# Conditioned projection, then a Hadamard-quantized ternary feed-forward network with residual

A Trainium2 kernel in raw Bass, and a series of changes to it. Each change is traced through the code, then its result is given.

Sixteen tiles of two sample pairs each pass through a software pipeline in which projection, first quantization, up projection, Hadamard split and second quantization run at lags 0 to 4. SP loads `x_all` and `w_diag` and stores `out_sb`. Pool does the input butterflies and the squaring, the tensor engine does projection, Hadamard products, transposes and both matmuls, and the scalar and vector engines round, scale and evacuate PSUM. The raw weights are staged in the upper pairs of `x_all` and their ternary form in `tail`, so SP waits on `s_wtern` before it loads those pairs. Every hand-over is a counted semaphore.

## The reference

~~~python
import numpy as np
import jax
import jax.numpy as jnp
def _softmax(x, axis=-1):
    return jax.nn.softmax(x, axis=axis)
def _gelu(x):
    return jax.nn.gelu(x, approximate=True)
def _silu(x):
    return jax.nn.silu(x)
def _sigmoid(x):
    return jax.nn.sigmoid(x)
def _layernorm(x, axis=-1, eps=1e-05):
    m = jnp.mean(x, axis=axis, keepdims=True)
    v = jnp.var(x, axis=axis, keepdims=True)
    return (x - m) / jnp.sqrt(v + eps)
def _scatter_add(tgt, idx, src, axis=0):
    return tgt.at[idx].add(src)
def _segment_sum(src, seg, n):
    return jax.ops.segment_sum(src, seg, n)
kernel_name = 'mk_adaln_ffn_d1_seqx_r4_cd39a7'
def setup_inputs(seed: int=0):
    np.random.seed(seed)
    _w = jnp.asarray
    def _rec_inputs():
        import jax
        import jax.numpy as jnp
        _rk = jax.random.key(seed)
        x = -7.109e-05 + 0.9999 * jax.random.normal(jax.random.fold_in(_rk, 1), (64, 64, 512), jnp.float32)
        _lenS = 64 - jax.random.randint(jax.random.fold_in(_rk, 7), (64,), 0, max(1, 64 // 4) + 1, jnp.int32)
        _lenS2 = 64 - jax.random.randint(jax.random.fold_in(_rk, 8), (64,), 0, max(1, 64 // 4) + 1, jnp.int32)
        itok_B_1_198 = jax.random.randint(jax.random.fold_in(_rk, 11), (64,), 1, 199, jnp.int32)
        return (x, itok_B_1_198)
    x, itok_B_1_198 = _rec_inputs()
    def _L0_cond_setup():
        import jax, jax.numpy as jnp
        import numpy as np
        B, C, T = (128, 64, 512)
        S, D = (200, 64)
        key = jax.random.key(seed)
        k1, k2, k3 = jax.random.split(key, 3)
        x = jax.random.normal(k1, (B, C, T), dtype=jnp.float32)
        conditions = jax.random.randint(k2, (B,), 0, S, dtype=jnp.int64)
        weights = jax.random.normal(k3, (S, C, D), dtype=jnp.float32) / jnp.sqrt(jnp.float32(C))
        return {'x': x, 'conditions': conditions, 'weights': weights}
    _L0_cond_all = _L0_cond_setup()
    _L0_cond_in = {k: v for k, v in _L0_cond_all.items() if k in ('weights',)}
    del _L0_cond_all
    def _L0_ffn_setup():
        import jax, jax.numpy as jnp
        import numpy as np
        ACT_BITS = 8
        HIDDEN = 512
        INTERMEDIATE = 1024
        EPS = 1e-05
        def fwht(x):
            shape = x.shape
            n = shape[-1]
            x = x.reshape(-1, n)
            h = 1
            while h < n:
                x = x.reshape(-1, n // (2 * h), 2, h)
                a, b = (x[:, :, 0, :], x[:, :, 1, :])
                x = jnp.stack((a + b, a - b), axis=2).reshape(-1, n)
                h *= 2
            return (x * (1.0 / np.sqrt(n))).reshape(shape)
        def _ste(x, q):
            return x + jax.lax.stop_gradient(q - x)
        def act_quant(x, bits):
            qb = float(2 ** (bits - 1) - 1)
            scale = qb / jnp.clip(jnp.max(jnp.abs(x), axis=-1, keepdims=True), EPS, None)
            q = jnp.clip(jnp.round(x * scale), -qb, qb) / scale
            return _ste(x, q)
        def weight_quant(w):
            scale = jnp.clip(jnp.mean(jnp.abs(w)), EPS, None)
            q = jnp.clip(jnp.round(w / scale), -1.0, 1.0) * scale
            return _ste(w, q)
        def hbitlinear(x, w, bits):
            xq = act_quant(fwht(x), bits)
            wq = weight_quant(w)
            return jnp.einsum('bsd,fd->bsf', xq, wq)
        key = jax.random.key(seed)
        k1, k2, k3 = jax.random.split(key, 3)
        hidden_states = jax.random.normal(k1, (4, 1024, HIDDEN), dtype=jnp.float32)
        w_up = jax.random.normal(k2, (INTERMEDIATE, HIDDEN), dtype=jnp.float32) * 0.02
        w_down = jax.random.normal(k3, (HIDDEN, INTERMEDIATE), dtype=jnp.float32) * 0.02
        return {'hidden_states': hidden_states, 'w_up': w_up, 'w_down': w_down}
    _L0_ffn_all = _L0_ffn_setup()
    _L0_ffn_in = {k: v for k, v in _L0_ffn_all.items() if k in ('w_up', 'w_down')}
    del _L0_ffn_all
    return {'x': x, 'itok_B_1_198': itok_B_1_198, 'L0_cond_weights': _L0_cond_in['weights'], 'L0_ffn_w_up': _L0_ffn_in['w_up'], 'L0_ffn_w_down': _L0_ffn_in['w_down']}
def reference(x, itok_B_1_198, L0_cond_weights, L0_ffn_w_up, L0_ffn_w_down):
    import jax
    import jax.numpy as jnp
    def _L0_cond_ref(x, conditions, weights):
        import jax, jax.numpy as jnp
        import numpy as np
        B, C, T = (128, 64, 512)
        S, D = (200, 64)
        w = weights[conditions]
        return jnp.einsum('bct,bcd->bdt', x, w)
    def _L0_ffn_ref(hidden_states, w_up, w_down):
        import jax, jax.numpy as jnp
        import numpy as np
        ACT_BITS = 8
        HIDDEN = 512
        INTERMEDIATE = 1024
        EPS = 1e-05
        def fwht(x):
            shape = x.shape
            n = shape[-1]
            x = x.reshape(-1, n)
            h = 1
            while h < n:
                x = x.reshape(-1, n // (2 * h), 2, h)
                a, b = (x[:, :, 0, :], x[:, :, 1, :])
                x = jnp.stack((a + b, a - b), axis=2).reshape(-1, n)
                h *= 2
            return (x * (1.0 / np.sqrt(n))).reshape(shape)
        def _ste(x, q):
            return x + jax.lax.stop_gradient(q - x)
        def act_quant(x, bits):
            qb = float(2 ** (bits - 1) - 1)
            scale = qb / jnp.clip(jnp.max(jnp.abs(x), axis=-1, keepdims=True), EPS, None)
            q = jnp.clip(jnp.round(x * scale), -qb, qb) / scale
            return _ste(x, q)
        def weight_quant(w):
            scale = jnp.clip(jnp.mean(jnp.abs(w)), EPS, None)
            q = jnp.clip(jnp.round(w / scale), -1.0, 1.0) * scale
            return _ste(w, q)
        def hbitlinear(x, w, bits):
            xq = act_quant(fwht(x), bits)
            wq = weight_quant(w)
            return jnp.einsum('bsd,fd->bsf', xq, wq)
        h = hbitlinear(hidden_states, w_up, ACT_BITS)
        h = jnp.square(jax.nn.relu(h))
        return hbitlinear(h, w_down, ACT_BITS)
    x = x + _L0_ffn_ref(_L0_cond_ref(x, itok_B_1_198, L0_cond_weights), L0_ffn_w_up, L0_ffn_w_down)
    return x
_drawn_inputs = setup_inputs
def setup_inputs(seed=0):
    import zlib
    import numpy as np
    out = dict(_drawn_inputs(seed))
    spreads = {}
    factors = {}
    for name, (base, spread) in spreads.items():
        noise = np.random.default_rng([zlib.crc32(name.encode()), seed]).standard_normal(out[name].shape)
        drawn = base * np.exp(spread * noise) if base else spread * noise
        out[name] = jnp.asarray(drawn.astype(out[name].dtype))
    for name, factor in factors.items():
        out[name] = (out[name] * factor).astype(out[name].dtype)
    return out
~~~

## The kernel

This version passes the check below.

~~~python
import numpy as np
import concourse.bass as bass
from concourse import mybir
from contextlib import ExitStack
FP32 = mybir.dt.float32
FP32R = mybir.dt.float32r
BF16 = mybir.dt.bfloat16
INT16 = mybir.dt.int16
INT32 = mybir.dt.int32
ALU = mybir.AluOpType
ACT = mybir.ActivationFunctionType
AX = mybir.AxisListType
P = 128
B, C, T = 64, 64, 512
F = 1024
PAIRS = B // 2
KP = 2
TOK = KP * P
TILES = PAIRS // KP
TC = T // P
FC = F // P
S_SETS = 200
EPS = 1e-5
QB = 127.0
NORM_T = float(np.float32(1.0 / np.sqrt(T)))
NORM_F = 1.0 / 32.0
BIAS16 = 16384
RINT = float(3 << 22) + BIAS16
LAG_B, LAG_C, LAG_M, LAG_D = 1, 2, 3, 4
STEPS = TILES + LAG_D
LOADED = 16 * 2 * KP
W_PAIRS = PAIRS - 24
def ffn_kernel(nc, x, cond, w_cond, w_up, w_down, had, out):
    x_v = x.rearrange("(j two) c t -> (two c) j t", two=2)
    out_v = out.rearrange("(j two) c t -> (two c) j t", two=2)
    w_up_v = w_up.rearrange("(a p) t -> p a t", p=P)
    w_down_v = w_down.rearrange("(q p) f -> p q f", p=P)
    ctx = ExitStack()
    with ctx:
        def sb(name, shape, dt):
            return ctx.enter_context(nc.sbuf_tensor(name, shape, dt))
        def pb(name, shape, dt):
            return ctx.enter_context(nc.psum_tensor(name, shape, dt))
        def sem(name):
            return ctx.enter_context(nc.semaphore(name))
        x_all = sb("x_all", [P, PAIRS, T], FP32)
        w_diag = sb("w_diag", [P, PAIRS, P], FP32)
        cond_sb = sb("cond_sb", [1, B], INT32)
        had_r = sb("had_r", [P, 2, 256], FP32R)
        ident = sb("ident", [P, P], BF16)
        ones = sb("ones", [P, P], FP32)
        w_upT = sb("w_upT", [P, TC, F], BF16)
        w_downT = sb("w_downT", [P, FC, T], BF16)
        x_half = sb("x_half", [P, KP, 2, 256], FP32)
        xb = [sb(f"xb{i}", [P, KP, TC, P], FP32) for i in range(2)]
        y_hi = [sb(f"y_hi{i}", [P, TC, TOK], FP32R) for i in range(2)]
        y_lo = [sb(f"y_lo{i}", [P, TC, TOK], FP32R) for i in range(2)]
        z_rint = [sb(f"z_rint{k}", [P, T], FP32) for k in range(KP)]
        zqT = [sb(f"zqT{i}", [P, TC, TOK], BF16) for i in range(2)]
        h_pos = [sb(f"h_pos{i}", [P, 2, TOK], FP32) for i in range(2)]
        g = [sb(f"g{i}", [P, FC, TOK], FP32) for i in range(2)]
        g2 = sb("g2", [P, 2, 4, TOK], FP32)
        p4 = [gi[:, :, :].rearrange("p (h l a) n -> p h l (a n)", h=2, l=2) for gi in g]
        p_hi = [sb(f"p_hi{i}", [P, FC, TOK], FP32R) for i in range(2)]
        p_lo = [sb(f"p_lo{i}", [P, FC, TOK], FP32R) for i in range(2)]
        u_rint = sb("u_rint", [P, F], FP32)
        tail = sb("tail", [P, KP * (T + F // 2)], FP32)
        out_sb = [tail[:, k * T:(k + 1) * T] for k in range(KP)]
        uqT = [tail[:, KP * T + k * (F // 2):KP * T + (k + 1) * (F // 2)].bitcast(BF16)
               .rearrange("p (m n) -> p m n", m=FC) for k in range(KP)]
        w_neg = x_all[:, W_PAIRS:W_PAIRS + 4, :].rearrange("p j t -> p (j t)").bitcast(BF16)
        w_raw = [x_all[:, W_PAIRS + 4 + 8 * i:W_PAIRS + 12 + 8 * i, :].rearrange("p j t -> p (j t)")
                 for i in range(2)]
        had_f = x_all[:, W_PAIRS + 20, :].rearrange("p (i n) -> p i n", i=2)
        w_tern = tail[:, :].bitcast(BF16)
        z_max = sb("z_max", [P, KP], FP32)
        z_abs = sb("z_abs", [P, KP], FP32)
        z_deq = sb("z_deq", [P, PAIRS], FP32)
        z_mul = sb("z_mul", [P, KP], FP32)
        z_up = sb("z_up", [P, KP], FP32)
        kappa = sb("kappa", [P, KP], FP32)
        u_max = sb("u_max", [P, KP], FP32)
        u_abs = sb("u_abs", [P, KP], FP32)
        u_rec = sb("u_rec", [P, KP], FP32)
        u_mul = sb("u_mul", [P, KP], FP32)
        u_deq = sb("u_deq", [P, KP], FP32)
        w_abs = sb("w_abs", [P, 2], FP32)
        w_scale = sb("w_scale", [P, 2], FP32)
        w_half = sb("w_half", [P, 2], FP32)
        w_nhalf = sb("w_nhalf", [P, 2], FP32)
        w_up_norm = sb("w_up_norm", [P, 1], FP32)
        w_down_q = sb("w_down_q", [P, 1], FP32)
        y_ps = pb("y_ps", [P, 2, TOK], FP32)
        z_ps = pb("z_ps", [P, T], FP32)
        t_ps = pb("t_ps", [P, FC, P], BF16)
        h_ps = [pb(f"h_ps{i}", [P, 2, TOK], FP32) for i in range(2)]
        u_ps = pb("u_ps", [P, F], FP32)
        o_ps = pb("o_ps", [P, T], FP32)
        tw_ps = [h[:, :, :].rearrange("p a n -> p (a n)").bitcast(BF16) for h in h_ps]
        s_cond = sem("cond_loaded")
        s_x = [sem(f"x_loaded{i}") for i in range(2)]
        s_wc = [sem(f"w_cond_loaded{i}") for i in range(2)]
        s_had = sem("had_loaded")
        s_wraw = [sem("w_up_loaded"), sem("w_down_loaded")]
        s_store = [sem(f"out_stored{k}") for k in range(KP)]
        s_zero = sem("w_diag_zeroed")
        s_const = sem("constants_ready")
        s_hr = sem("had_r_ready")
        s_wabs = sem("w_abs_ready")
        s_wsum = sem("w_sum_ready")
        s_wsc = sem("w_scale_step")
        s_wneg = sem("w_neg_ready")
        s_wtern = sem("w_tern_ready")
        s_wtp = sem("w_transposed")
        s_wT = sem("w_T_ready")
        s_xh = sem("x_half_ready")
        s_xb = sem("xb_ready")
        s_y = sem("y_ready")
        s_yhi = sem("y_hi_ready")
        s_ylo = sem("y_lo_ready")
        s_z = sem("z_ready")
        s_zmax = sem("z_max_ready")
        s_zdeq = sem("z_deq_ready")
        s_zkeep = sem("z_deq_kept")
        s_zmul = sem("z_mul_ready")
        s_zup = sem("z_up_ready")
        s_kap = sem("kappa_ready")
        s_zr = sem("z_rint_ready")
        s_zt = sem("z_transposed")
        s_zqT = sem("zqT_ready")
        s_h = sem("h_ready")
        s_hp = sem("h_pos_ready")
        s_g = sem("g_ready")
        s_g2 = sem("g2_ready")
        s_p4 = sem("p4_ready")
        s_phi = sem("p_hi_ready")
        s_plo = sem("p_lo_ready")
        s_u = sem("u_ready")
        s_umax = sem("u_max_ready")
        s_uabs = sem("u_abs_ready")
        s_urec = sem("u_rec_ready")
        s_umul = sem("u_mul_ready")
        s_udeq = sem("u_deq_ready")
        s_ur = sem("u_rint_ready")
        s_ut = sem("u_transposed")
        s_uqT = sem("uqT_ready")
        s_o = sem("o_ready")
        s_out = sem("out_ready")
        block = ctx.enter_context(nc.Block())
        def after(eng, semaphore, count):
            if isinstance(count, int) and count <= 0:
                return
            eng.wait_ge(semaphore, count)
        def tile_of(half, par, lag):
            q, r = divmod(par - lag, 2)
            return 2 * (half + q) + r, half + q, r
        def run_steps(eng, step, extra=None):
            first = LAG_D + 2
            for s in range(first):
                step(s // 2, s % 2, s)
                if extra:
                    extra(s)
            with eng.Fori(first // 2, TILES // 2) as half:
                step(half, 0, None)
                step(half, 1, None)
            for s in range(TILES, STEPS):
                step(s // 2, s % 2, s)
        def active(s, lag):
            return s is None or 0 <= s - lag < TILES
        @block.sync
        def _(sp):
            sp.dma_start(cond_sb[:, :], cond.rearrange("(o b) -> o b", o=1)).then_inc(s_cond, 16)
            sp.wait_ge(s_cond, 16)
            def load_tiles(half):
                for par in range(2):
                    pair = sp.snap((2 * half + par) * KP)
                    before = sp.snap(LOADED * half) if not isinstance(half, int) else LOADED * half
                    after(sp, s_x[par], before)
                    after(sp, s_wc[par], before)
                    sp.wait_ge(s_zero, 1)
                    sp.dma_start(x_all[:, bass.ds(pair, KP), :],
                                 x_v[:, bass.ds(pair, KP), :]).then_inc(s_x[par], LOADED)
                    for n in range(2 * KP):
                        row = sp.value_load(cond_sb[0:1, bass.ds(2 * pair + n, 1)],
                                            min_val=0, max_val=S_SETS - 1)
                        lo = C * (n % 2)
                        sp.dma_start(
                            w_diag[lo:lo + C, bass.ds(pair + n // 2, 1), lo:lo + C],
                            w_cond[bass.ds(row, 1), :, :].rearrange("s c d -> c s d"),
                        ).then_inc(s_wc[par], 16)
            split = W_PAIRS // (2 * KP)
            for half in range(split):
                load_tiles(half)
            sp.wait_ge(s_wtern, 2)
            with sp.Fori(split, TILES // 2) as half:
                load_tiles(half)
            with sp.Fori(0, TILES) as t:
                for k in range(KP):
                    pair = sp.snap(KP * t + k)
                    done = sp.snap(pair + 1)
                    sp.wait_ge(s_out, done)
                    sp.wait_ge(s_wtern, 2)
                    sp.dma_start(out_v[:, bass.ds(pair, 1), :],
                                 out_sb[k].rearrange("p (o t) -> p o t", o=1)).then_inc(s_store[k], 16)
            for k in range(KP):
                sp.wait_ge(s_store[k], 16 * TILES)
        @block.gpsimd
        def _(pool):
            nc.gpsimd.memset(w_diag[:, :, :], 0.0).then_inc(s_zero, 1)
            nc.gpsimd.memset(ones[:, :], 1.0).then_inc(s_const, 1)
            nc.gpsimd.memset(ident[:, :], 0.0).then_inc(s_const, 1)
            pool.wait_ge(s_const, 2)
            nc.gpsimd.affine_select(out=ident[:, :], in_=ident[:, :], compare_op=ALU.not_equal, fill=1.0,
                                    base=0, pattern=[[-1, P]], channel_multiplier=1).then_inc(s_const, 1)
            def x_butterflies(t, half, par):
                pool.wait_ge(s_x[par], LOADED * (half + 1))
                xt = x_all[:, bass.ds(t * KP, KP), :].rearrange("p j (h n) -> p j h n", h=2)
                after(pool, s_xb, 2 * t)
                for n, op in enumerate((ALU.add, ALU.subtract)):
                    nc.gpsimd.tensor_tensor(x_half[:, :, n, :], xt[:, :, 0, :], xt[:, :, 1, :], op).then_inc(s_xh, 1)
                pool.wait_ge(s_xh, 2 * t + 2)
                after(pool, s_y, 2 * t - 2)
                xh = x_half[:, :, :, :].rearrange("p j h (l n) -> p j h l n", l=2)
                xo = xb[par][:, :, :, :].rearrange("p j (h l) n -> p j h l n", l=2)
                for n, op in enumerate((ALU.add, ALU.subtract)):
                    nc.gpsimd.tensor_tensor(xo[:, :, :, n, :], xh[:, :, :, 0, :], xh[:, :, :, 1, :], op)\
                        .then_inc(s_xb, 1)
            def square(t, par, u):
                pool.wait_ge(s_hp, 4 * t + u + 1)
                if u == 0:
                    after(pool, s_plo, t - 1)
                r = h_pos[u % 2][:, :, :]
                nc.gpsimd.tensor_tensor(g[par][:, 2 * u:2 * u + 2, :], r, r, ALU.mult).then_inc(s_g, 1)
            def step(half, par, s):
                c, _, cp = tile_of(half, par, LAG_C)
                if active(s, LAG_C):
                    square(c, cp, 0)
                    square(c, cp, 1)
                a, ah, ap = tile_of(half, par, -1)
                if s is None or s + 1 < TILES:
                    x_butterflies(a, ah, ap)
                if active(s, LAG_C):
                    square(c, cp, 2)
                    square(c, cp, 3)
            x_butterflies(0, 0, 0)
            for s in range(LAG_D + 2):
                step(s // 2, s % 2, s)
            with pool.Fori((LAG_D + 2) // 2, TILES // 2 - 1) as half:
                step(half, 0, None)
                step(half, 1, None)
            for s in range(TILES - 2, STEPS):
                step(s // 2, s % 2, s)
        @block.scalar
        def _(act):
            act.dma_start(w_raw[0].rearrange("p (a n) -> p a n", a=FC), w_up_v).then_inc(s_wraw[0], 16)
            act.dma_start(had_f, had).then_inc(s_had, 16)
            act.dma_start(w_raw[1].rearrange("p (a n) -> p a n", a=TC), w_down_v).then_inc(s_wraw[1], 16)
            def weight_abs(n):
                act.wait_ge(s_wraw[n], 16)
                nc.scalar.activation(w_neg, w_raw[n], ACT.Abs,
                                     accum_out=w_abs[:, n:n + 1]).then_inc(s_wabs, 1)
            def step(half, par, s):
                a, _, ap = tile_of(half, par, 0)
                b, _, bp = tile_of(half, par, LAG_B)
                c, _, cp = tile_of(half, par, LAG_C)
                m, _, mp = tile_of(half, par, LAG_M)
                d, _, dp = tile_of(half, par, LAG_D)
                def quant_u(k):
                    n = KP * d + k
                    act.wait_ge(s_umul, n + 1)
                    after(act, s_ut, n)
                    nc.scalar.activation(u_rint[:, :], u_ps[:, :], ACT.Copy, scale=u_mul[:, k:k + 1],
                                         bias=RINT).then_inc(s_ur, 1)
                def quant_z(k):
                    n = KP * b + k
                    act.wait_ge(s_zmul, n + 1)
                    after(act, s_zt, n - 1)
                    nc.scalar.activation(z_rint[k][:, :], z_ps[:, :], ACT.Copy, scale=z_mul[:, k:k + 1],
                                         bias=RINT).then_inc(s_zr, 1)
                def y_high(h):
                    act.wait_ge(s_y, 2 * a + h + 1)
                    if h == 0:
                        after(act, s_z, KP * (a - 1))
                    nc.scalar.activation(y_hi[ap][:, 2 * h:2 * h + 2, :], y_ps[:, :, :], ACT.Copy).then_inc(s_yhi, 1)
                def relu(u):
                    n = 4 * c + u
                    act.wait_ge(s_h, n + 1)
                    after(act, s_g, n - 1)
                    nc.scalar.activation(h_pos[u % 2][:, :, :], h_ps[u % 2][:, :, :], ACT.Relu)\
                        .then_inc(s_hp, 1)
                def p_high():
                    act.wait_ge(s_p4, 2 * m + 2)
                    after(act, s_u, KP * (m - 1))
                    nc.scalar.activation(p_hi[mp][:, :, :], g[mp][:, :, :],
                                         ACT.Copy).then_inc(s_phi, 1)
                def z_evac(k):
                    n = KP * b + k
                    act.wait_ge(s_zt, n + 1)
                    if k == 0:
                        after(act, s_h, 4 * (b - 1))
                    nc.scalar.activation(zqT[bp][:, :, k * P:(k + 1) * P],
                                         t_ps[:, 0:TC, :].bitcast(INT16), ACT.Copy,
                                         bias=float(-BIAS16)).then_inc(s_zqT, 1)
                on_a, on_b, on_c, on_m, on_d = (active(s, lag) for lag in (0, LAG_B, LAG_C, LAG_M, LAG_D))
                if on_d:
                    quant_u(0)
                if on_a:
                    y_high(0)
                if on_c:
                    relu(0)
                if on_b:
                    quant_z(0)
                if on_d:
                    quant_u(1)
                if on_a:
                    y_high(1)
                if on_c:
                    relu(1)
                if on_b:
                    quant_z(1)
                if on_m:
                    p_high()
                if on_b:
                    z_evac(0)
                if on_c:
                    relu(2)
                    relu(3)
                if on_b:
                    z_evac(1)
            weight_abs(0)
            act.wait_ge(s_wabs, 1)
            weight_abs(1)
            run_steps(act, step)
        @block.tensor
        def _(pe):
            pe.wait_ge(s_const, 3)
            pe.wait_ge(s_hr, 1)
            def weight_transposes(n, u):
                pe.wait_ge(s_wtern, n + 1)
                after(pe, s_wT, 4 * n + u - 1)
                src = w_tern
                for i in range(8):
                    if n == 0:
                        at = i * T + u * P
                    else:
                        at = (i % TC) * F + (2 * u + i // TC) * P
                    mm = nc.tensor.transpose(tw_ps[u % 2][:, i * P:(i + 1) * P], src[:, at:at + P], ident[:, :])
                mm.then_inc(s_wtp, 1)
            def step(half, par, s):
                a, ah, ap = tile_of(half, par, 0)
                b, _, bp = tile_of(half, par, LAG_B)
                c, _, cp = tile_of(half, par, LAG_C)
                d, _, dp = tile_of(half, par, LAG_D)
                on_a, on_b, on_c, on_d = (active(s, lag) for lag in (0, LAG_B, LAG_C, LAG_D))
                def project(h):
                    if h == 0:
                        pe.wait_ge(s_xb, 2 * a + 2)
                        pe.wait_ge(s_wc[ap], LOADED * (ah + 1))
                    after(pe, s_ylo, 2 * a + h)
                    for l in range(2):
                        for j in range(KP):
                            mm = nc.tensor.matmul(y_ps[:, l, j * P:(j + 1) * P], xb[ap][:, j, 2 * h + l, :],
                                                  w_diag[:, bass.ds(a * KP + j, 1), :].rearrange("p o n -> p (o n)"),
                                                  start=True, stop=True)
                    mm.then_inc(s_y, 1)
                def had_z(k):
                    if k == 0:
                        pe.wait_ge(s_ylo, 2 * b + 2)
                    after(pe, s_zr, KP * b + k)
                    for q in range(TC):
                        for part in (y_hi, y_lo):
                            mm = nc.tensor.matmul(z_ps[:, q * P:(q + 1) * P], part[bp][:, q, k * P:(k + 1) * P],
                                                  had_r[:, 0, 0:P], start=(part is y_hi), stop=(part is y_lo))
                    mm.then_inc(s_z, 1)
                def turn_z(k):
                    pe.wait_ge(s_zr, KP * b + k + 1)
                    after(pe, s_zqT, KP * b + k)
                    if on_d:
                        pe.wait_ge(s_uqT, KP * d + KP)
                    elif s is not None and s > LAG_D:
                        pe.wait_ge(s_uqT, KP * TILES)
                    low = z_rint[k][:, :].bitcast(BF16).rearrange("p (n two) -> p n two", two=2)
                    for q in range(TC):
                        mm = nc.tensor.transpose(t_ps[:, q, :], low[:, q * P:(q + 1) * P, 0], ident[:, :])
                    mm.then_inc(s_zt, 1)
                def up(u):
                    if u == 0:
                        pe.wait_ge(s_zqT, KP * c + KP)
                    after(pe, s_hp, 4 * c + u - 1)
                    for i in range(2):
                        f = 2 * u + i
                        for q in range(TC):
                            mm = nc.tensor.matmul(h_ps[u % 2][:, i, :], w_upT[:, q, f * P:(f + 1) * P],
                                                  zqT[cp][:, q, :], start=(q == 0), stop=(q == TC - 1))
                    mm.then_inc(s_h, 1)
                def had_u(k):
                    if k == 0:
                        pe.wait_ge(s_plo, d + 1)
                    after(pe, s_ur, KP * d + k)
                    for blk in range(4):
                        for i in range(2):
                            for part in (p_hi, p_lo):
                                mm = nc.tensor.matmul(u_ps[:, blk * 256:(blk + 1) * 256],
                                                      part[dp][:, 2 * blk + i, k * P:(k + 1) * P], had_r[:, i, :],
                                                      start=(i == 0 and part is p_hi),
                                                      stop=(i == 1 and part is p_lo))
                    mm.then_inc(s_u, 1)
                def turn_u(k):
                    pe.wait_ge(s_ur, KP * d + k + 1)
                    after(pe, s_uqT, KP * d + k)
                    if on_b:
                        pe.wait_ge(s_zqT, KP * b)
                    else:
                        pe.wait_ge(s_zqT, KP * TILES)
                    low = u_rint[:, :].bitcast(BF16).rearrange("p (n two) -> p n two", two=2)
                    for m in range(FC):
                        mm = nc.tensor.transpose(t_ps[:, m, :], low[:, m * P:(m + 1) * P, 0], ident[:, :])
                    mm.then_inc(s_ut, 1)
                def down(k):
                    pe.wait_ge(s_uqT, KP * d + k + 1)
                    after(pe, s_out, KP * d + k)
                    for m in range(FC):
                        mm = nc.tensor.matmul(o_ps[:, :], uqT[k][:, m, :], w_downT[:, m, :],
                                              start=(m == 0), stop=(m == FC - 1))
                    mm.then_inc(s_o, 1)
                if s == LAG_D:
                    pe.wait_ge(s_wT, 8)
                if on_d:
                    had_u(0)
                if on_a:
                    project(0)
                if s == LAG_C:
                    pe.wait_ge(s_wT, 4)
                if on_c:
                    up(0)
                if on_b:
                    had_z(0)
                if on_d:
                    turn_u(0)
                    had_u(1)
                if on_a:
                    project(1)
                if on_c:
                    up(1)
                if on_b:
                    had_z(1)
                if on_d:
                    down(0)
                    turn_u(1)
                if on_b:
                    turn_z(0)
                if on_c:
                    up(2)
                    up(3)
                if on_b:
                    turn_z(1)
                if on_d:
                    down(1)
            def extra(s):
                if s == LAG_C - 1:
                    pe.wait_ge(s_wabs, 2)
                    nc.tensor.matmul(o_ps[:, 0:2], ones[:, :], w_abs[:, :], start=True, stop=True).then_inc(s_wsum, 1)
                    for u in range(4):
                        weight_transposes(0, u)
                if s == LAG_D - 1:
                    pe.wait_ge(s_hp, 8)
                    for u in range(4):
                        weight_transposes(1, u)
            run_steps(pe, step, extra)
        @block.vector
        def _(dve):
            dve.wait_ge(s_had, 16)
            nc.vector.tensor_copy(had_r[:, :, :], had_f).then_inc(s_hr, 1)
            def weight_scales():
                dve.wait_ge(s_wsum, 1)
                nc.vector.tensor_scalar(w_scale[:, :], o_ps[:, 0:2], 1.0 / (F * T), EPS, ALU.mult, ALU.max)\
                    .then_inc(s_wsc, 1)
                dve.wait_ge(s_wsc, 1)
                nc.vector.tensor_scalar(w_half[:, :], w_scale[:, :], 0.5, None, ALU.mult).then_inc(s_wsc, 1)
                nc.vector.tensor_scalar(w_nhalf[:, :], w_scale[:, :], -0.5, None, ALU.mult).then_inc(s_wsc, 1)
                nc.vector.tensor_scalar(w_up_norm[:, :], w_scale[:, 0:1], NORM_T, None, ALU.mult).then_inc(s_wsc, 1)
                nc.vector.tensor_scalar(w_down_q[:, :], w_scale[:, 1:2], NORM_F / QB, None, ALU.mult).then_inc(s_wsc, 1)
                dve.wait_ge(s_wsc, 5)
            def weight_ternary(n):
                raw = w_raw[n]
                after(dve, s_wtern, n)
                after(dve, s_wtp, 4 * n)
                nc.vector.tensor_scalar(w_neg, raw, w_nhalf[:, n:n + 1], None, ALU.is_lt).then_inc(s_wneg, 1)
                dve.wait_ge(s_wneg, n + 1)
                nc.vector.scalar_tensor_tensor(out=w_tern, in0=raw, scalar=w_half[:, n:n + 1],
                                               in1=w_neg, op0=ALU.is_gt, op1=ALU.subtract).then_inc(s_wtern, 1)
            def weight_evac(n, u):
                dve.wait_ge(s_wtp, 4 * n + u + 1)
                if n == 0:
                    dst = w_upT[:, u, :]
                else:
                    dst = w_downT[:, 2 * u:2 * u + 2, :].rearrange("p m t -> p (m t)")
                nc.vector.tensor_copy(dst, tw_ps[u % 2]).then_inc(s_wT, 1)
            def step(half, par, s):
                a, _, ap = tile_of(half, par, 0)
                b, bh, bp = tile_of(half, par, LAG_B)
                m, _, mp = tile_of(half, par, LAG_M)
                d, dh, dp = tile_of(half, par, LAG_D)
                def y_low(h):
                    dve.wait_ge(s_yhi, 2 * a + h + 1)
                    if h == 0:
                        after(dve, s_z, KP * (a - 1))
                    nc.vector.tensor_tensor(y_lo[ap][:, 2 * h:2 * h + 2, :], y_ps[:, :, :],
                                            y_hi[ap][:, 2 * h:2 * h + 2, :].bitcast(FP32), ALU.subtract)\
                        .then_inc(s_ylo, 1)
                def z_scale(k):
                    n = KP * b + k
                    dve.wait_ge(s_z, n + 1)
                    nc.vector.tensor_reduce(z_max[:, k:k + 1], z_ps[:, :], AX.X, ALU.max,
                                            apply_absolute_value=True).then_inc(s_zmax, 1)
                    dve.wait_ge(s_zmax, n + 1)
                    nc.vector.tensor_scalar(z_abs[:, k:k + 1], z_max[:, k:k + 1], EPS / NORM_T, 1.0 / QB, ALU.max, ALU.mult)\
                        .then_inc(s_zdeq, 1)
                    dve.wait_ge(s_zdeq, n + 1)
                    after(dve, s_zr, n - 1)
                    nc.vector.reciprocal(z_mul[:, k:k + 1], z_abs[:, k:k + 1]).then_inc(s_zmul, 1)
                    nc.vector.tensor_copy(z_deq[:, bass.ds(n, 1)], z_abs[:, k:k + 1]).then_inc(s_zkeep, 1)
                def token_kappa():
                    dve.wait_ge(s_zkeep, KP * d + KP)
                    nc.vector.tensor_scalar(z_up[:, :], z_deq[:, bass.ds(KP * d, KP)], w_up_norm[:, 0:1], None,
                                            ALU.mult).then_inc(s_zup, 1)
                    dve.wait_ge(s_zup, d + 1)
                    nc.vector.tensor_tensor(kappa[:, :], z_up[:, :], z_up[:, :], ALU.mult).then_inc(s_kap, 1)
                def u_scale(k):
                    n = KP * d + k
                    i = slice(k, k + 1)
                    dve.wait_ge(s_u, n + 1)
                    nc.vector.tensor_reduce(u_max[:, i], u_ps[:, :], AX.X, ALU.max,
                                            apply_absolute_value=True).then_inc(s_umax, 1)
                    dve.wait_ge(s_umax, n + 1)
                    dve.wait_ge(s_kap, d + 1)
                    nc.vector.tensor_scalar(u_abs[:, i], u_max[:, i], kappa[:, i], EPS / NORM_F, ALU.mult, ALU.max)\
                        .then_inc(s_uabs, 1)
                    dve.wait_ge(s_uabs, n + 1)
                    nc.vector.reciprocal(u_rec[:, i], u_abs[:, i]).then_inc(s_urec, 1)
                    nc.vector.tensor_scalar(u_deq[:, i], u_abs[:, i], w_down_q[:, 0:1], None, ALU.mult)\
                        .then_inc(s_udeq, 1)
                    dve.wait_ge(s_urec, n + 1)
                    after(dve, s_ur, n - 1)
                    nc.vector.tensor_scalar(u_mul[:, i], u_rec[:, i], kappa[:, i], QB, ALU.mult, ALU.mult)\
                        .then_inc(s_umul, 1)
                def g_outer():
                    dve.wait_ge(s_g, 4 * m + 4)
                    after(dve, s_p4, 2 * m)
                    for n, op in enumerate((ALU.add, ALU.subtract)):
                        nc.vector.tensor_tensor(g2[:, n, :, :], g[mp][:, 0:4, :], g[mp][:, 4:8, :], op)\
                            .then_inc(s_g2, 1)
                def g_inner():
                    dve.wait_ge(s_g2, 2 * m + 2)
                    for n, op in enumerate((ALU.add, ALU.subtract)):
                        nc.vector.tensor_tensor(p4[mp][:, :, n, :],
                                                g2[:, :, 0:2, :].rearrange("p h a n -> p h (a n)"),
                                                g2[:, :, 2:4, :].rearrange("p h a n -> p h (a n)"), op)\
                            .then_inc(s_p4, 1)
                def p_low():
                    dve.wait_ge(s_phi, m + 1)
                    after(dve, s_u, KP * (m - 1))
                    nc.vector.tensor_tensor(p_lo[mp][:, :, :], g[mp][:, :, :],
                                            p_hi[mp][:, :, :].bitcast(FP32), ALU.subtract).then_inc(s_plo, 1)
                def u_evac(k):
                    n = KP * d + k
                    dve.wait_ge(s_ut, n + 1)
                    after(dve, s_o, n - 1)
                    nc.vector.tensor_scalar(uqT[k][:, :, :], t_ps[:, :, :].bitcast(INT16), float(-BIAS16), None,
                                            ALU.add).then_inc(s_uqT, 1)
                def residual(k):
                    n = KP * d + k
                    dve.wait_ge(s_o, n + 1)
                    dve.wait_ge(s_udeq, n + 1)
                    after(dve, s_store[k], 16 * d)
                    nc.vector.scalar_tensor_tensor(
                        out=out_sb[k], in0=o_ps[:, :], scalar=u_deq[:, k:k + 1],
                        in1=x_all[:, bass.ds(n, 1), :].rearrange("p o t -> p (o t)"),
                        op0=ALU.mult, op1=ALU.add).then_inc(s_out, 1)
                on_a, on_b, on_m, on_d = (active(s, lag) for lag in (0, LAG_B, LAG_M, LAG_D))
                if on_m:
                    g_outer()
                if on_d:
                    token_kappa()
                    u_scale(0)
                if on_m:
                    g_inner()
                if on_a:
                    y_low(0)
                if on_b:
                    z_scale(0)
                if on_d:
                    u_evac(0)
                    u_scale(1)
                if on_a:
                    y_low(1)
                if on_b:
                    z_scale(1)
                if on_m:
                    p_low()
                if on_d:
                    residual(0)
                    u_evac(1)
                    residual(1)
            def extra(s):
                if s == 1:
                    weight_scales()
                    weight_ternary(0)
                    for u in range(4):
                        weight_evac(0, u)
                if s == 2:
                    weight_ternary(1)
                if s == 3:
                    for u in range(4):
                        weight_evac(1, u)
            run_steps(dve, step, extra)
def hadamard(n):
    h = np.ones((1, 1), np.float32)
    while h.shape[0] < n:
        h = np.block([[h, h], [h, -h]])
    return np.ascontiguousarray(h, dtype=np.float32)
_INS = ['x', 'itok_B_1_198', 'L0_cond_weights', 'L0_ffn_w_up', 'L0_ffn_w_down']
def kernel(**inputs):
    import numpy as _np
    import concourse.bacc as _bacc
    from concourse import mybir as _mybir
    from concourse.bass_utils import run_bass_kernel_spmd as _run
    nc = _bacc.Bacc("TRN2", target_bir_lowering=False, num_devices=1)
    arrays, args = {}, []
    had = _np.ascontiguousarray(hadamard(256).reshape(2, 128, 256).transpose(1, 0, 2))
    for name, a in [(n, _np.ascontiguousarray(inputs[n])) for n in _INS] + [("hadamard", had)]:
        arrays[f"in_{name}_dram"] = a
        args.append(nc.dram_tensor(f"in_{name}_dram", a.shape, _mybir.dt.from_np(a.dtype), kind="ExternalInput").ap())
    out = nc.dram_tensor("out_0_dram", (64, 64, 512), _mybir.dt.float32, kind="ExternalOutput").ap()
    ffn_kernel(nc, *args, out)
    r = _run(nc, [arrays], core_ids=[0])
    return r.results[0]["out_0_dram"]
~~~

## The check

Each version is built for the chip and then run in the instruction-level simulator with its race detector on. The run must end, and the outputs must be finite and agree with the reference within bounds. A version can fail by a data race (a PSUM bank conflict among them), a semaphore race, a deadlock, NaN or inf, wrong values, a read of memory that it has not written, or a refusal by the build. The simulator fills memory that was never written with NaN and refuses most reads of bytes that still belong to an earlier tile.

## Change 1, to the kernel above

~~~diff
--- before.py
+++ after.py
@@ -121,7 +121,6 @@
         s_z = sem("z_ready")
         s_zmax = sem("z_max_ready")
         s_zdeq = sem("z_deq_ready")
-        s_zkeep = sem("z_deq_kept")
         s_zmul = sem("z_mul_ready")
         s_zup = sem("z_up_ready")
         s_kap = sem("kappa_ready")
@@ -171,36 +170,32 @@
         def _(sp):
             sp.dma_start(cond_sb[:, :], cond.rearrange("(o b) -> o b", o=1)).then_inc(s_cond, 16)
             sp.wait_ge(s_cond, 16)
+            sp.wait_ge(s_zero, 1)
             def load_tiles(half):
                 for par in range(2):
-                    pair = sp.snap((2 * half + par) * KP)
-                    before = sp.snap(LOADED * half) if not isinstance(half, int) else LOADED * half
-                    after(sp, s_x[par], before)
-                    after(sp, s_wc[par], before)
-                    sp.wait_ge(s_zero, 1)
-                    sp.dma_start(x_all[:, bass.ds(pair, KP), :],
-                                 x_v[:, bass.ds(pair, KP), :]).then_inc(s_x[par], LOADED)
+                    t = 2 * half + par
+                    sp.wait_ge(s_x[par], 16 * half)
+                    sp.wait_ge(s_wc[par], 16 * 2 * KP * half)
+                    sp.dma_start(x_all[:, bass.ds(t * KP, KP), :],
+                                 x_v[:, bass.ds(t * KP, KP), :]).then_inc(s_x[par], 16)
                     for n in range(2 * KP):
-                        row = sp.value_load(cond_sb[0:1, bass.ds(2 * pair + n, 1)],
+                        row = sp.value_load(cond_sb[0:1, bass.ds(t * (2 * KP) + n, 1)],
                                             min_val=0, max_val=S_SETS - 1)
                         lo = C * (n % 2)
                         sp.dma_start(
-                            w_diag[lo:lo + C, bass.ds(pair + n // 2, 1), lo:lo + C],
+                            w_diag[lo:lo + C, bass.ds(t * KP + n // 2, 1), lo:lo + C],
                             w_cond[bass.ds(row, 1), :, :].rearrange("s c d -> c s d"),
                         ).then_inc(s_wc[par], 16)
             split = W_PAIRS // (2 * KP)
-            for half in range(split):
+            with sp.Fori(0, split) as half:
                 load_tiles(half)
             sp.wait_ge(s_wtern, 2)
             with sp.Fori(split, TILES // 2) as half:
                 load_tiles(half)
             with sp.Fori(0, TILES) as t:
                 for k in range(KP):
-                    pair = sp.snap(KP * t + k)
-                    done = sp.snap(pair + 1)
-                    sp.wait_ge(s_out, done)
-                    sp.wait_ge(s_wtern, 2)
-                    sp.dma_start(out_v[:, bass.ds(pair, 1), :],
+                    sp.wait_ge(s_out, KP * t + k + 1)
+                    sp.dma_start(out_v[:, bass.ds(t * KP + k, 1), :],
                                  out_sb[k].rearrange("p (o t) -> p o t", o=1)).then_inc(s_store[k], 16)
             for k in range(KP):
                 sp.wait_ge(s_store[k], 16 * TILES)
@@ -213,7 +208,7 @@
             nc.gpsimd.affine_select(out=ident[:, :], in_=ident[:, :], compare_op=ALU.not_equal, fill=1.0,
                                     base=0, pattern=[[-1, P]], channel_multiplier=1).then_inc(s_const, 1)
             def x_butterflies(t, half, par):
-                pool.wait_ge(s_x[par], LOADED * (half + 1))
+                pool.wait_ge(s_x[par], 16 * (half + 1))
                 xt = x_all[:, bass.ds(t * KP, KP), :].rearrange("p j (h n) -> p j h n", h=2)
                 after(pool, s_xb, 2 * t)
                 for n, op in enumerate((ALU.add, ALU.subtract)):
@@ -253,7 +248,7 @@
         @block.scalar
         def _(act):
             act.dma_start(w_raw[0].rearrange("p (a n) -> p a n", a=FC), w_up_v).then_inc(s_wraw[0], 16)
-            act.dma_start(had_f, had).then_inc(s_had, 16)
+            act.dma_start(had_f[:, :, :], had).then_inc(s_had, 16)
             act.dma_start(w_raw[1].rearrange("p (a n) -> p a n", a=TC), w_down_v).then_inc(s_wraw[1], 16)
             def weight_abs(n):
                 act.wait_ge(s_wraw[n], 16)
@@ -470,7 +465,7 @@
         @block.vector
         def _(dve):
             dve.wait_ge(s_had, 16)
-            nc.vector.tensor_copy(had_r[:, :, :], had_f).then_inc(s_hr, 1)
+            nc.vector.tensor_copy(had_r[:, :, :], had_f[:, :, :]).then_inc(s_hr, 1)
             def weight_scales():
                 dve.wait_ge(s_wsum, 1)
                 nc.vector.tensor_scalar(w_scale[:, :], o_ps[:, 0:2], 1.0 / (F * T), EPS, ALU.mult, ALU.max)\
@@ -510,18 +505,17 @@
                         .then_inc(s_ylo, 1)
                 def z_scale(k):
                     n = KP * b + k
+                    deq = z_deq[:, bass.ds(n, 1)]
                     dve.wait_ge(s_z, n + 1)
                     nc.vector.tensor_reduce(z_max[:, k:k + 1], z_ps[:, :], AX.X, ALU.max,
                                             apply_absolute_value=True).then_inc(s_zmax, 1)
                     dve.wait_ge(s_zmax, n + 1)
-                    nc.vector.tensor_scalar(z_abs[:, k:k + 1], z_max[:, k:k + 1], EPS / NORM_T, 1.0 / QB, ALU.max, ALU.mult)\
+                    nc.vector.tensor_scalar(deq, z_max[:, k:k + 1], EPS / NORM_T, 1.0 / QB, ALU.max, ALU.mult)\
                         .then_inc(s_zdeq, 1)
                     dve.wait_ge(s_zdeq, n + 1)
                     after(dve, s_zr, n - 1)
-                    nc.vector.reciprocal(z_mul[:, k:k + 1], z_abs[:, k:k + 1]).then_inc(s_zmul, 1)
-                    nc.vector.tensor_copy(z_deq[:, bass.ds(n, 1)], z_abs[:, k:k + 1]).then_inc(s_zkeep, 1)
+                    nc.vector.reciprocal(z_mul[:, k:k + 1], deq).then_inc(s_zmul, 1)
                 def token_kappa():
-                    dve.wait_ge(s_zkeep, KP * d + KP)
                     nc.vector.tensor_scalar(z_up[:, :], z_deq[:, bass.ds(KP * d, KP)], w_up_norm[:, 0:1], None,
                                             ALU.mult).then_inc(s_zup, 1)
                     dve.wait_ge(s_zup, d + 1)
~~~

The change rolls the first load loop, lowers the `s_x` increment to 16, drops several waits and snaps, and has `z_scale` work directly in `z_deq` without `s_zkeep`. Two things are to be checked: whether the remaining waits order each `z_deq` write before `token_kappa` reads it, and whether the `s_x` thresholds in `load_tiles` and `x_butterflies` match the new increment.

The `tensor_scalar` into `deq` raises `s_zdeq` once per pair, and the vector queue itself passes `dve.wait_ge(s_zdeq, n + 1)` before `reciprocal` reads `deq`. `token_kappa` reads columns `2d` and `2d + 1`. Those belong to a tile whose `z_scale` ran three steps earlier (`LAG_B` is 1, `LAG_D` is 4), so the queue has already waited for `s_zdeq >= 2d + 2`. The Trainium skill's page "VectorE: DVE Perf Modes" asks for a semaphore between a write and a same-engine read, and `s_zdeq` is that semaphore.

Each parity issues one x load per `half` with `.then_inc(s_x[par], 16)`, so the total through that `half` is `16 * (half + 1)`, the threshold in `x_butterflies`. `load_tiles` waits for `16 * half` first, which is 0 on the first trip, so one load per semaphore is in flight. Four `w_diag` loads of 16 make 64 per `half`, matching `16 * 2 * KP * half` and `LOADED * (ah + 1)`.

The `s_zero` wait now precedes both load loops, and `sp.wait_ge(s_wtern, 2)` still precedes the store loop on SP's queue.

Verdict: it passes the check.

Result: the version passed the check.

## Change 2, on top of change 1

~~~diff
--- before.py
+++ after.py
@@ -28,8 +28,7 @@
 RINT = float(3 << 22) + BIAS16
 LAG_B, LAG_C, LAG_M, LAG_D = 1, 2, 3, 4
 STEPS = TILES + LAG_D
-LOADED = 16 * 2 * KP
-W_PAIRS = PAIRS - 24
+W_PAIRS = PAIRS - 20
 def ffn_kernel(nc, x, cond, w_cond, w_up, w_down, had, out):
     x_v = x.rearrange("(j two) c t -> (two c) j t", two=2)
     out_v = out.rearrange("(j two) c t -> (two c) j t", two=2)
@@ -46,6 +45,7 @@
         x_all = sb("x_all", [P, PAIRS, T], FP32)
         w_diag = sb("w_diag", [P, PAIRS, P], FP32)
         cond_sb = sb("cond_sb", [1, B], INT32)
+        had_f = sb("had_f", [P, 2, 256], FP32)
         had_r = sb("had_r", [P, 2, 256], FP32R)
         ident = sb("ident", [P, P], BF16)
         ones = sb("ones", [P, P], FP32)
@@ -71,10 +71,8 @@
         w_neg = x_all[:, W_PAIRS:W_PAIRS + 4, :].rearrange("p j t -> p (j t)").bitcast(BF16)
         w_raw = [x_all[:, W_PAIRS + 4 + 8 * i:W_PAIRS + 12 + 8 * i, :].rearrange("p j t -> p (j t)")
                  for i in range(2)]
-        had_f = x_all[:, W_PAIRS + 20, :].rearrange("p (i n) -> p i n", i=2)
         w_tern = tail[:, :].bitcast(BF16)
         z_max = sb("z_max", [P, KP], FP32)
-        z_abs = sb("z_abs", [P, KP], FP32)
         z_deq = sb("z_deq", [P, PAIRS], FP32)
         z_mul = sb("z_mul", [P, KP], FP32)
         z_up = sb("z_up", [P, KP], FP32)
@@ -350,7 +348,7 @@
                 def project(h):
                     if h == 0:
                         pe.wait_ge(s_xb, 2 * a + 2)
-                        pe.wait_ge(s_wc[ap], LOADED * (ah + 1))
+                        pe.wait_ge(s_wc[ap], 16 * 2 * KP * (ah + 1))
                     after(pe, s_ylo, 2 * a + h)
                     for l in range(2):
                         for j in range(KP):
~~~

The change gives `had_f` its own SBUF tensor, moves the weight staging in `x_all` up through `W_PAIRS`, and deletes `z_abs` and `LOADED`. Two things are to be checked: whether the tiles loaded before the `s_wtern` wait stay clear of `w_neg` and `w_raw` under the new `split`, and whether all SBUF tensors, with `had_f` added, fit in a partition.

`W_PAIRS` is now 12, so `split` is `12 // 4` = 3 and the loop before `sp.wait_ge(s_wtern, 2)` loads tiles 0 to 5, pairs 0 to 11. `w_neg` takes pairs 12 to 15, `w_raw[0]` 16 to 23 and `w_raw[1]` 24 to 31. The early loads stay clear of the staging, and the staging ends exactly at `PAIRS` = 32.

The tensors are allocated in program order. Per partition, `x_all` takes 65536 bytes, `w_diag` 16384, `cond_sb` through `ones` 3072 without `had_f`, `w_upT` and `w_downT` 16384, and `x_half` through `h_pos` 40960. `g`, `g2`, `p_hi`, `p_lo` and `u_rint` take 61440. That is 203776, and `had_f` at 2 * 256 * 4 bytes adds 2048, making 205824. `tail` asks for 2 * 1024 * 4 = 8192 more, which reaches 214016.

The Trainium skill's page "SBUF — State Buffer" leaves about 208 KiB, 212992 bytes, after the descriptor scratch. The sum is 1024 bytes over it. The deleted `z_abs` holds eight bytes per partition, and that tensor is declared after `tail`, so the allocation of `tail` cannot be met.

Verdict: the build refuses it.

Result: the version was refused by the build.

~~~text
AssertionError: ran out of SBUF while allocating tensor tail (dt.float32[128, 2048]); need 8192B, have 7008B (base=222336, top=229344)
  line 627, in kernel: ffn_kernel(nc, *args, out)
  line 67, in ffn_kernel: tail = sb("tail", [P, KP * (T + F // 2)], FP32)
  line 40, in sb: return ctx.enter_context(nc.sbuf_tensor(name, shape, dt))
~~~

## Change 3, to the kernel above

~~~diff
--- before.py
+++ after.py
@@ -213,7 +213,7 @@
             nc.gpsimd.affine_select(out=ident[:, :], in_=ident[:, :], compare_op=ALU.not_equal, fill=1.0,
                                     base=0, pattern=[[-1, P]], channel_multiplier=1).then_inc(s_const, 1)
             def x_butterflies(t, half, par):
-                pool.wait_ge(s_x[par], LOADED * (half + 1))
+                pool.wait_ge(s_x[par], 16 * (half + 1))
                 xt = x_all[:, bass.ds(t * KP, KP), :].rearrange("p j (h n) -> p j h n", h=2)
                 after(pool, s_xb, 2 * t)
                 for n, op in enumerate((ALU.add, ALU.subtract)):
@@ -253,7 +253,7 @@
         @block.scalar
         def _(act):
             act.dma_start(w_raw[0].rearrange("p (a n) -> p a n", a=FC), w_up_v).then_inc(s_wraw[0], 16)
-            act.dma_start(had_f, had).then_inc(s_had, 16)
+            act.dma_start(had_f[:, :, :], had).then_inc(s_had, 16)
             act.dma_start(w_raw[1].rearrange("p (a n) -> p a n", a=TC), w_down_v).then_inc(s_wraw[1], 16)
             def weight_abs(n):
                 act.wait_ge(s_wraw[n], 16)
~~~

The change lowers the `s_x` threshold in `x_butterflies` from `LOADED * (half + 1)` to `16 * (half + 1)` and slices `had_f` explicitly in its load. Two things are to be checked: whether reaching the new threshold means that the `x_all` pairs of that `half` have landed, and whether `had_f[:, :, :]` names the same bytes and shape as `had_f`.

The x load in `load_tiles` still carries `.then_inc(s_x[par], LOADED)`, and `LOADED` is 16 * 2 * 2 = 64. `x_butterflies` reads those `x_all` pairs behind `pool.wait_ge(s_x[par], 16 * (half + 1))`, which is 16 for tile 0. The Trainium skill's page "DMA: Bandwidth & Descriptors" says that for an increment above 16 the issuing sequencer adds the excess, here 48, and that only the full count means all data has landed. The count can thus reach 16 while pairs 0 and 1 are still in flight, and the first `tensor_tensor` into `x_half` may read bytes that have not arrived.

The same line holds a second fault. For `half` = 1 the threshold is 32, already exceeded by the 64 of `half` 0, so tile 2 is not waited for at all. Pool calls `x_butterflies(0, 0, 0)` before any step, so tile 0's part-way wait is met first.

`had_f` is pair 28 of `x_all` viewed as 128 by 2 by 256. Three full slices keep all 512 elements per partition, so that edit is harmless.

Verdict: it fails with a semaphore race.

Result: the version failed with a semaphore race.

~~~text
SemaphoreRace: Pool (I-587) waits for semaphore $101 x_loaded0 >= 16, which can be met part-way through SP (I-55) (incremented it to 64): on hardware the wait may pass before all of it has landed.
~~~
